# A change to a kernel

A Trainium2 kernel in raw Bass. Each change is traced through the code before it is run; then its result is given, and at the end why.

## The inputs

From the reference program:

~~~python
kernel_name = 'mk_decoder_postln_d1_seqx_r8_c1c582'
~~~

The reference program's inputs, by name, type and shape:

~~~text
x: float32 [16, 128, 128]
ctx_768: float32 [16, 128, 96]
L0_attn_Wq: float32 [128, 128]
L0_attn_Wk: float32 [128, 128]
L0_attn_Wv: float32 [128, 128]
L0_attn_Wo: float32 [128, 128]
L0_xattn_Wv: float32 [64, 128]
L0_xattn_bv: float32 [64]
L0_xattn_Wt: float32 [64, 96]
L0_xattn_bt: float32 [64]
L0_ffn_gate_w: float32 [128, 8]
L0_ffn_w1: float32 [8, 128, 512]
L0_ffn_b1: float32 [8, 512]
L0_ffn_w2: float32 [8, 512, 128]
L0_ffn_b2: float32 [8, 128]
~~~

## The kernel

This version passes the check below. Parts that the changes do not touch are left out, as marked.

~~~python
from contextlib import ExitStack
import concourse.bass as bass
from concourse import mybir
F32 = mybir.dt.float32
F16 = mybir.dt.float16
BF16 = mybir.dt.bfloat16
I32 = mybir.dt.int32
U32 = mybir.dt.uint32
ALU = mybir.AluOpType
ACT = mybir.ActivationFunctionType
AX_X = mybir.AxisListType.X
P = 128
HEADS, HD = 16, 8
EXPERTS, TOP = 8, 2
LN_EPS = 1e-5
# ... lines 16 to 18 left out
W1_SCALE = 16.0
def decoder_layer(nc, x, xT, ctxT, w_qkvT, w_oT, w_xvT, b_v, w_tT, b_t, gate_w, w1, b1T, w2, b2, out):
    T = x.shape[0]
    TILES = T // P
    PAIRS = TILES // 2
    CD, XH = ctxT.shape[0], w_tT.shape[1]
    FF = w1.shape[2]
    FC = FF // P
    ET = 2 * P
    SLOTS = TOP * T // ET + EXPERTS - 1
    RING = 4
# ... lines 30 to 33 left out
    RETURN, WEIGHT = P, P + 1
    ROW = P + 2
# ... lines 36 to 38 left out
    with ExitStack() as ctx:
        def sb(name, shape, dt=F32):
            return ctx.enter_context(nc.sbuf_tensor(name, shape, dt))
        def sem(name):
            return ctx.enter_context(nc.semaphore(name))
# ... lines 44 to 51 left out
        w1_raw = sb("w1_raw", [P, EXPERTS * FF])
        w1_hi = sb("w1_hi", [P, EXPERTS * FF], F16)
        w1_lo = sb("w1_lo", [P, EXPERTS * FF], F16)
# ... lines 55 to 57 left out
        ident = sb("ident", [P, P])
        ident16 = sb("ident16", [P, P], F16)
        upto = sb("upto", [P, P])
        before = sb("before", [P, P], BF16)
        ones = sb("ones", [P, P])
        ones16 = sb("ones16", [P, P], BF16)
        half = sb("half", [P, TILES])
        iota_e = sb("iota_e", [P, EXPERTS])
# ... lines 66 to 90 left out
        qn = sb("qn", [P, 2, P])
        prod = sb("prod", [P, 2, SCAN])
# ... lines 93 to 102 stand in the diff
        vsq = sb("vsq", [XH, 2 * P])
        vn2 = sb("vn2", [P, 2])
        ivn = sb("ivn", [P, 2])
        wcos = sb("wcos", [P, 2, P])
# ... lines 107 to 137 stand in the diff
        cup_i = sb("cup_i", [P, EXPERTS], I32)
# ... lines 139 to 153 left out
        xrow = cut_up(kv, ROW)
# ... lines 155 to 158 left out
        xeT = [sb(f"xeT{r}", [P, 2 * ET], F16) for r in range(2)]
# ... lines 160 to 171 left out
        QKV = ps[:, 0:2, :]
        CUM = [bank[2], bank[3]]
        TR, MM, DOT, GATE = bank[4], bank[5], bank[6], bank[7]
        HB = [[bank[2 * h + f // 2][:, f % 2 * ET:(f % 2 + 1) * ET] for f in range(FC)] for h in range(2)]
        XB = [bank[4], bank[5]]
        YB = [bank[6], bank[7]]
        ld_wqkv, ld_w, ld_ctx, ld_big, ld_w1 = sem("ld_wqkv"), sem("ld_w"), sem("ld_ctx"), sem("ld_big"), sem("ld_w1")
        ld_x = [sem(f"ld_x{p}") for p in range(2)]
        ld_xT = [sem(f"ld_xT{p}") for p in range(2)]
# ... lines 181 to 199 stand in the diff
        norm_in, st1_in, wcos_ok, r2_ok, st2_in, gate_in, row_in = (
# ... lines 201 to 218 stand in the diff
        out_dram = out.rearrange("(t p) d -> p t d", p=P)
        y_dram = y_rows[0:TOP * T, :].rearrange("(k t p) d -> p k t d", k=TOP, p=P)
# ... lines 221 to 238 left out
        def near(j, i, r, d):
# ... lines 240 to 245 stand in the diff
            eng.sem_inc(apart, 1)
        def at_least(eng, s, value):
            if not isinstance(value, int) or value > 0:
                eng.wait_ge(s, value)
# ... lines 250 to 256 left out
        def outer_operands(p, t, d0, ds):
            k = phi[p][:, t, P:2 * P].rearrange("p (h d o) -> p d h o", d=HD, o=1)[:, d0:d0 + ds, :, :]
            v = v_sb[:, t, :].rearrange("p (o h e) -> p o h e", o=1, e=HD)
            o = kv[:, t, d0 * P:(d0 + ds) * P].rearrange("p (d h e) -> p d h e", d=ds, e=HD)
            return k.broadcast_to([P, ds, HEADS, HD]), v.broadcast_to([P, ds, HEADS, HD]), o
# ... lines 262 to 268 left out
        def _(sp):
            def load_xT(n, p):
                at_least(sp, qkv_ps, n - 1)
                sp.dma_start(xT_sb[p][:, :], xT_dram[:, n, :]).then_inc(ld_xT[p], 16)
            def load_x(n, p):
                at_least(sp, y_read, n - 1)
# ... lines 275 to 281 stand in the diff
            load_xT(1, 1)
            load_x(0, 0)
            for dst, src in ((wo, w_oT), (wxv, w_xvT), (bv, b_v), (gw, gate_w)):
                sp.dma_start(dst[:, :], src).then_inc(ld_w, 16)
# ... lines 286 to 318 left out
        def _(pool):
# ... lines 320 to 338 left out
            pool.iota(returns[:, :, :], [[P, TILES], [T, TOP]], base=0, channel_multiplier=1).then_inc(consts, 1)
            pool.iota(iota_ei[:, :], [[1, EXPERTS]], base=0, channel_multiplier=0).then_inc(consts, 1)
            pool.iota(base_ei[:, :], [[CAP, EXPERTS]], base=0, channel_multiplier=0).then_inc(consts, 1)
            pool.iota(iota_ji[:, :], [[1, SLOTS]], base=0, channel_multiplier=0).then_inc(consts, 1)
# ... lines 343 to 420 stand in the diff
            pipeline(pool, step)
            def give_back(j, i, r):
                wait_apart(pool, (yw_ok, 2 * (j + 1)), (ridx_ok, j + 1))
# ... lines 424 to 439 left out
        def _(pe):
# ... lines 441 to 461 left out
            def project(n, p, h):
# ... lines 463 to 467 left out
                for t in range(2):
                    last = pe.matmul(QKV[:, t, 0:3 * P], xT_sb[p][:, t * P:(t + 1) * P], wqkv[:, :], start=True, stop=True)
                last.then_inc(qkv_ps, 1)
            def cum_k(n, p):
                if at(n, 0):
                    pe.wait_ge(consts, 8)
                pe.wait_ge(phi_ok, n + 1)
                pe.wait_ge(qkv_read, 3 * (n + 1))
                for t in range(2):
                    last = pe.matmul(QKV[:, t, 3 * P:4 * P], upto[:, :], phi[p][:, t, P:2 * P], start=True, stop=True)
# ... lines 478 to 485 stand in the diff
            def attend(m, t):
                pe.wait_ge(prod_ok, 4 * m + 2 * t + 2)
                at_least(pe, oT_ok, m)
                for d in range(HD):
                    last = pe.matmul(TR[:, t * P:(t + 1) * P], prod[:, t, d * P:(d + 1) * P], ident[:, :],
# ... lines 491 to 513 left out
            def cross_dots(m):
                pe.wait_ge(vT_ok, 2 * (m + 1))
                for t in range(2):
                    pe.matmul(DOT[:, 2 * P + t:2 * P + t + 1], vsq[:, t * P:(t + 1) * P], ones[0:XH, 0:1], start=True, stop=True)
                    last = pe.matmul(DOT[:, t * P:(t + 1) * P], vT[:, t * P:(t + 1) * P],
                                     tT[:, bass.ds(2 * P * m + t * P, P)], start=True, stop=True)
                last.then_inc(dot_ps, 1)
            def turn_x2(m, p):
                pe.wait_ge(x2_ok, 2 * (m + 1))
# ... lines 523 to 529 stand in the diff
                pe.wait_ge(pos_read, m + 1)
                for t in range(2):
                    last = pe.matmul(GATE[:, t * EXPERTS:(t + 1) * EXPERTS], x2T[:, t * P:(t + 1) * P], gw[:, :],
                                     start=True, stop=True)
                last.then_inc(gate_ps, 1)
            def positions(m, p):
                pe.wait_ge(member_ok, m + 1)
                pe.wait_ge(macc_ok, m + 1)
                for t in range(2):
# ... lines 539 to 542 left out
                    last = pe.matmul(o, ones16[:, :], macc[p][:, :], start=False, stop=True)
# ... lines 544 to 617 left out
            pe.wait_ge(w1hi_ok, EXPERTS)
            pe.wait_ge(w1lo_ok, EXPERTS)
            pe.wait_ge(ld_big, 16 * BIG_LOADS)
            pe.wait_ge(table_ok, 3)
# ... lines 622 to 632 stand in the diff
            def layer1(j, i, r, e):
                pe.wait_ge(xe_ok, j + 1)
                at_least(pe, g_ok, FC * (j - 1))
                for f in range(FC):
                    o = HB[r % 2][f]
                    hi = w1_hi[:, bass.ds(e * FF + f * P, P)]
                    pe.matmul(o, hi, xeT[r % 2][:, 0:ET], start=True, stop=False)
                    pe.matmul(o, hi, xeT[r % 2][:, ET:2 * ET], start=False, stop=False)
                    last = pe.matmul(o, w1_lo[:, bass.ds(e * FF + f * P, P)], xeT[r % 2][:, 0:ET], start=False, stop=True)
# ... lines 642 to 663 left out
        def _(act):
# ... lines 665 to 669 left out
            def ctx_out():
                act.wait_ge(ld_ctx, 16 * CTX_LOADS)
                for c in range(T // 512):
                    act.wait_ge(tproj, c + 1)
                    cols = slice(c * 512, (c + 1) * 512)
# ... lines 675 to 679 left out
            def ctx_row_out(c):
                act.wait_ge(itnrow_ps, c + 1)
                act.activation(itn_row[:, c * 512:(c + 1) * 512], [DOT, GATE][c % 2][:, :], ACT.Copy).then_inc(itnrow_ok, 1)
            def qkv_out(n):
                act.wait_ge(qkv_ps, n + 1)
                at_least(act, phi_ok, n)
# ... lines 686 to 704 stand in the diff
                act.activation(x1T[:, :], DOT[:, 0:2 * P], ACT.Copy).then_inc(x1T_ok, 1)
            def v_out(m):
                act.wait_ge(vT_ps, m + 1)
                at_least(act, dot_ps, m)
# ... lines 709 to 733 stand in the diff
                    act.activation(wcos[:, t, :], itn_row[:, bass.ds(2 * P * m + t * P, P)], ACT.Copy,
                                   scale=ivn[:, t:t + 1]).then_inc(wcos_ok, 1)
# ... lines 736 to 763 stand in the diff
                    return
                if s4:
# ... lines 766 to 779 stand in the diff
                    ctx_turned()
                    ctx_row_out(0)
                if s2:
# ... lines 783 to 798 left out
            act.wait_ge(table_ok, 1)
# ... lines 800 to 812 stand in the diff
                act.wait_ge(nmr3_ok, q + 1)
                act.wait_ge(rstd3_ok, q + 1)
                for t in range(t0, t1):
                    act.activation(o_sb[:, t, :], z[:, t, :], ACT.Identity, bias=nmr3[:, t:t + 1],
                                   scale=rstd3[:, t:t + 1]).then_inc(o_ok, 1)
        @block.vector
        def _(dve):
            def link(s, count, ins):
                ins.then_inc(s, 1)
                dve.wait_ge(s, count)
# ... lines 823 to 828 stand in the diff
                dve.tensor_copy(iota_e[:, :], iota_ei[:, :]).then_inc(vconsts, 1)
# ... lines 830 to 832 left out
            def ctx_norms_out():
                dve.wait_ge(tnorm, 1)
                dve.tensor_scalar(tn2[:, :], GATE[:, 0:TILES], TINY, None, ALU.max).then_inc(tn2_ok, 1)
            def features(n, p):
# ... lines 837 to 846 stand in the diff
                dve.tensor_tensor(qk[:, :, :], phi[p][:, :, 0:P], QKV[:, :, 3 * P:4 * P], ALU.mult).then_inc(kcum_read, 1)
            def norm_sum(n):
                dve.wait_ge(kcum_read, n + 1)
                dve.tensor_reduce(norm[:, :], qk[:, :, :].rearrange("p t (h d) -> p (t h) d", d=HD), AX_X,
# ... lines 851 to 874 left out
            def residual1(m, p, h):
                dve.wait_ge(y_ps, m + 1)
                dve.wait_ge(ld_x[p], 16 * (h + 1))
                at_least(dve, x1_ok, 2 * m)
                dve.tensor_tensor(r1[:, :, :], MM[:, 0:2 * P].rearrange("p (t d) -> p t d", t=2), x_sb[p][:, :, :],
                                  ALU.add).then_inc(y_read, 1)
# ... lines 881 to 895 stand in the diff
            def cosines(m):
# ... lines 897 to 900 left out
            def residual2(m, p):
                dve.wait_ge(dot_read, m + 1)
                dve.wait_ge(x1_ok, 2 * (m + 1))
                at_least(dve, x2_ok, 2 * m)
                dve.tensor_tensor(r2[p][:, :, :], ucos[:, :, :], x1[p][:, :, :], ALU.add).then_inc(r2_ok, 1)
# ... lines 906 to 972 stand in the diff
                dve.tensor_tensor(msum[:, :], member[p][:, 0, :], member[p][:, 1, :], ALU.add).then_inc(msum_ok, 1)
            def members_count(m, p):
                dve.wait_ge(msum_ok, m + 1)
                dve.tensor_tensor(macc[1 - p][:, :], macc[p][:, :], msum[:, :], ALU.add).then_inc(macc_ok, 1)
# ... lines 977 to 984 left out
            def row_pick(m):
                dve.wait_ge(pos_read, m + 2)
                dve.tensor_tensor(
                    placed[:, :, :].rearrange("p (t k) e -> p t k e", k=TOP),
# ... lines 989 to 1063 stand in the diff
                    more_constants()
                if s1:
                    q_dot_sum(n, p)
                if s4:
# ... lines 1068 to 1140 stand in the diff
            outer(0, 0, 0)
# ... lines 1142 to 1159 left out
            link(tsteps, 11, dve.scalar_tensor_tensor(out=row_j[:, :], in0=ej[:, :], scalar=float(CAP), in1=off_rows[:, :],
                                              op0=ALU.mult, op1=ALU.add))
            dve.tensor_copy(row_i[:, :], row_j[:, :]).then_inc(table_ok, 1)
            dve.tensor_scalar(e_i[:, :], ej[:, :], float(EXPERTS - 1), None, ALU.min).then_inc(table_ok, 1)
# ... lines 1164 to 1172 stand in the diff
                dve.tensor_copy(ridx[r][:, :], xrow[r][:, :, RETURN].bitcast(I32)).then_inc(ridx_ok, 1)
                dve.tensor_copy(wrow[r][:, :], xrow[r][:, :, WEIGHT]).then_inc(wrow_ok, 1)
# ... lines 1175 to 1255 left out
~~~

## The check

Each version is built for the chip and then run in the instruction-level simulator with its race detector on. The run must end, and the outputs must be finite and agree with the reference within bounds. A version can fail by a data race, a semaphore race, a deadlock, NaN or inf, wrong values, a read of memory that it has not written, or a refusal by the build. The simulator fills memory that was never written with NaN and refuses most reads of bytes that still belong to an earlier tile. The race detector takes semaphore waits and drains, with what follows from them, as order. Queue order serves between TensorE's matmuls and transposes, except in the row-tile case below; on another engine it does not order a compute instruction's write after an earlier compute instruction's read, whatever the distance. It also counts as data races, when nothing orders them, two engines on one PSUM bank and 32-partition quadrant, reads included; two matmuls from different row tiles of one tiling mode into one bank and quadrant; and two Pool instructions in which different Q7 cores both read or both write the same 16 partitions, the cores being counted from each operand's start partition. A wait on an engine's compute instruction covers its earlier compute instructions. Most reads of SBUF or PSUM bytes last written under another tensor's name are refused, padding included.

## Change 1, to the kernel above

~~~diff
--- before.py
+++ after.py
@@ -93,10 +93,10 @@
         oT = sb("oT", [P, 2 * P])
         r1 = sb("r1", [P, 2, P])
         st1 = sb("st1", [P, 2, 6])
-        mv1 = sb("mv1", [P, 2, 2])
-        ve1 = sb("ve1", [P, 2])
-        rstd1 = sb("rstd1", [P, 2])
-        nmr1 = sb("nmr1", [P, 2])
+        mv = sb("mv", [P, 4, 2])
+        ve = sb("ve", [P, 4])
+        rstd = sb("rstd", [P, 4])
+        nmr = sb("nmr", [P, 4])
         x1 = [sb(f"x1{p}", [P, 2, P]) for p in range(2)]
         x1T = sb("x1T", [P, 2 * P])
         vT = sb("vT", [XH, 2 * P])
@@ -107,31 +107,20 @@
         ucos = sb("ucos", [P, 2, P])
         r2 = [sb(f"r2{p}", [P, 2, P]) for p in range(2)]
         st2 = sb("st2", [P, 2, 6])
-        mv2 = [sb(f"mv2{p}", [P, 2, 2]) for p in range(2)]
-        ve2 = sb("ve2", [P, 2])
-        rstd2 = sb("rstd2", [P, 2])
-        nmr2 = sb("nmr2", [P, 2])
-        x2 = [sb(f"x2{p}", [P, 2, P]) for p in range(2)]
         x2_all = sb("x2_all", [P, TILES, P])
         x2T = sb("x2T", [P, 2 * P])
-        gmax = sb("gmax", [P, 2])
-        gdif = sb("gdif", [P, 2, EXPERTS])
-        gexp = sb("gexp", [P, 2, EXPERTS])
+        top8 = sb("top8", [P, 2, EXPERTS])
+        idx8 = sb("idx8", [P, 2, EXPERTS], U32)
+        gdif = sb("gdif", [P, 2])
+        share = sb("share", [P, 2, TOP])
         gsum = sb("gsum", [P, 2])
         rgsum = sb("rgsum", [P, 2])
-        score = sb("score", [P, 2, EXPERTS])
-        top8 = sb("top8", [P, 2, EXPERTS])
-        idx8 = sb("idx8", [P, 2, EXPERTS], U32)
-        wsum = sb("wsum", [P, 2])
-        rwsum = sb("rwsum", [P, 2])
-        chosen = sb("chosen", [P, 2, TOP])
         onehot = sb("onehot", [P, 2 * TOP, EXPERTS])
         member = [sb(f"member{p}", [P, 2, EXPERTS], BF16) for p in range(2)]
         macc = [sb(f"macc{p}", [P, EXPERTS], BF16) for p in range(2)]
         msum = sb("msum", [P, EXPERTS], BF16)
         place = sb("place", [P, 2, EXPERTS])
         placed = sb("placed", [P, 2 * TOP, EXPERTS])
-        rowf = sb("rowf", [P, 2 * TOP])
         rowi = [sb(f"rowi{p}", [P, 2 * TOP], I32) for p in range(2)]
         pay = [sb(f"pay{p}", [P, 2, TOP, ROW]) for p in range(2)]
         cnt_i = sb("cnt_i", [P, EXPERTS], I32)
@@ -181,19 +170,17 @@
         consts, vconsts = sem("consts"), sem("vconsts")
         tproj, tread, tnorm, tn2_ok, itn_ok, itnT_ps, itnT_ok, itnrow_ps, itnrow_ok = (
             sem(n) for n in ("tproj", "tread", "tnorm", "tn2_ok", "itn_ok", "itnT_ps", "itnT_ok", "itnrow_ps", "itnrow_ok"))
-        w1s_ok, w1hi_ok, w1lo_ok = sem("w1s_ok"), sem("w1hi_ok"), sem("w1lo_ok")
+        w1hi_ok, w1lo_ok = sem("w1hi_ok"), sem("w1lo_ok")
         qkv_ps, qkv_read, phi_ok, kv_ok, kcum_ps, kcum_read, qn_ok, cum_ps, prod_ok = (
             sem(n) for n in ("qkv_ps", "qkv_read", "phi_ok", "kv_ok", "kcum_ps", "kcum_read", "qn_ok", "cum_ps", "prod_ok"))
-        oT_ps, oT_ok, y_ps, y_read, mv1_ok, ve1_ok, rstd1_ok, nmr1_ok, x1_ok, x1T_ps, x1T_ok, vT_ps, vT_ok = (
-            sem(n) for n in ("oT_ps", "oT_ok", "y_ps", "y_read", "mv1_ok", "ve1_ok", "rstd1_ok", "nmr1_ok", "x1_ok", "x1T_ps",
-                             "x1T_ok", "vT_ps", "vT_ok"))
-        dot_ps, vn2_ok, ivn_ok, dot_read, mv2_ok, ve2_ok, rstd2_ok, nmr2_ok, x2_ok, x2T_ps, x2T_ok = (
-            sem(n) for n in ("dot_ps", "vn2_ok", "ivn_ok", "dot_read", "mv2_ok", "ve2_ok", "rstd2_ok", "nmr2_ok", "x2_ok",
-                             "x2T_ps", "x2T_ok"))
-        gate_ps, gdif_ok, gexp_ok, member_ok, macc_ok, pos_ps, pos_read, row_ok, hi_ok, low_ok = (
-            sem(n) for n in ("gate_ps", "gdif_ok", "gexp_ok", "member_ok", "macc_ok", "pos_ps", "pos_read", "row_ok", "hi_ok",
-                             "low_ok"))
-        apart, w_ok, msum_ok = sem("apart"), sem("w_ok"), sem("msum_ok")
+        oT_ps, oT_ok, y_ps, y_read, mv1_ok, mv2_ok, ve_ok, rstd_ok, nmr_ok, x1_ok, x1T_ps, x1T_ok, vT_ps, vT_ok = (
+            sem(n) for n in ("oT_ps", "oT_ok", "y_ps", "y_read", "mv1_ok", "mv2_ok", "ve_ok", "rstd_ok", "nmr_ok", "x1_ok",
+                             "x1T_ps", "x1T_ok", "vT_ps", "vT_ok"))
+        dot_ps, vn2_ok, ivn_ok, dot_read, x2_ok, x2T_ps, x2T_ok = (
+            sem(n) for n in ("dot_ps", "vn2_ok", "ivn_ok", "dot_read", "x2_ok", "x2T_ps", "x2T_ok"))
+        gate_ps, gdif_ok, gexp_ok, member_ok, macc_ok, pos_ps, pos_read, row_ok = (
+            sem(n) for n in ("gate_ps", "gdif_ok", "gexp_ok", "member_ok", "macc_ok", "pos_ps", "pos_read", "row_ok"))
+        apart, w_ok, msum_ok, share_ok = sem("apart"), sem("w_ok"), sem("msum_ok"), sem("share_ok")
         sent, returns_ok = sem("sent"), sem("returns_ok")
         kept = [sem(f"kept{p}") for p in range(2)]
         scattered = [sem(f"scattered{p}") for p in range(2)]
@@ -201,18 +188,18 @@
             sem(n) for n in ("norm_in", "st1_in", "wcos_ok", "r2_ok", "st2_in", "gate_in", "row_in"))
         cnt_ps, table_ok, tsteps, filled = sem("cnt_ps"), sem("table_ok"), sem("tsteps"), sem("filled")
         ld_row = [sem(f"ld_row{r}") for r in range(RING)]
-        xe_ps, xe_ok, ridx_ok, wrow_ok, h_ps, g_ok, y2_ps, y2_ok, yw_ok = (
-            sem(n) for n in ("xe_ps", "xe_ok", "ridx_ok", "wrow_ok", "h_ps", "g_ok", "y2_ps", "y2_ok", "yw_ok"))
+        xe_ps, xehi_ok, xe_ok, ridx_ok, wrow_ok, h_ps, g_ok, y2_ps, y2_ok, yw_ok = (
+            sem(n) for n in ("xe_ps", "xehi_ok", "xe_ok", "ridx_ok", "wrow_ok", "h_ps", "g_ok", "y2_ps", "y2_ok", "yw_ok"))
         returned = [sem(f"returned{r}") for r in range(RING)]
         GROUPS = [(0, 3), (3, 7), (7, 11), (11, 14), (14, TILES)]
         ld_y = [sem(f"ld_y{q}") for q in range(len(GROUPS))]
         POOL_GROUPS = (2, 3)
-        kv_pool = sem("kv_pool")
         z1_ok, z1_pool, z_ok = sem("z1_ok"), sem("z1_pool"), sem("z_ok")
         zsteps, mv3_ok, ve3_ok, rstd3_ok, nmr3_ok, o_ok, stored = (
             sem(n) for n in ("zsteps", "mv3_ok", "ve3_ok", "rstd3_ok", "nmr3_ok", "o_ok", "stored"))
         CONSTS = 16
         VCONSTS = 5
+        SPLIT_AT = {1: range(0, EXPERTS // 2), 2: range(EXPERTS // 2, EXPERTS)}
         W_LOADS, CTX_LOADS, BIG_LOADS = 4, 3, 3
         xT_dram = xT.rearrange("d (n c) -> d n c", c=2 * P)
         x_dram = x.rearrange("(n t p) d -> p n t d", t=2, p=P)
@@ -240,6 +227,8 @@
             return j + d, i + (r + d) // RING, (r + d) % RING
         def there(j):
             return not isinstance(j, int) or 0 <= j < SLOTS
+        def norm_events(n):
+            return n if not isinstance(n, int) or n < PAIRS else n + 1
         def wait_apart(eng, *pairs):
             for s, value in pairs:
                 at_least(eng, s, value)
@@ -275,7 +264,7 @@
                 sp.dma_start(x_sb[p][:, :, :], x_dram[:, n, :, :]).then_inc(ld_x[p], 16)
             def keep_x2(m, p):
                 sp.wait_ge(x2_ok, 2 * (m + 1))
-                sp.dma_start(x2_all[:, bass.ds(2 * m, 2), :], x2[p][:, :, :]).then_inc(kept[p], 16)
+                sp.dma_start(x2_all[:, bass.ds(2 * m, 2), :], pay[p][:, :, 0, 0:P]).then_inc(kept[p], 16)
             sp.sem_inc(kept[0], 16)
             sp.sem_inc(kept[1], 16)
             load_xT(0, 0)
@@ -343,78 +332,53 @@
             def inverse_norms():
                 pool.wait_ge(tn2_ok, 1)
                 pool.tensor_tensor(itn[:, :], tn2[:, :], half[:, :], ALU.pow).then_inc(itn_ok, 1)
-            def rstd1_of(m):
-                wait_apart(pool, (mv1_ok, 2 * (m + 1)), (nmr1_ok, m), (x1_ok, 2 * m))
-                pool.tensor_scalar(ve1[:, :], mv1[:, :, 1], LN_EPS, None, ALU.add).then_inc(ve1_ok, 1)
-                pool.wait_ge(ve1_ok, m + 1)
-                pool.tensor_tensor(rstd1[:, :], ve1[:, :], half[:, 0:2], ALU.pow).then_inc(rstd1_ok, 1)
+            def rstd_of(n, first, second):
+                lo, hi = 0 if first else 2, 4 if second else 2
+                k = norm_events(n) if second else n
+                if first:
+                    pool.wait_ge(mv1_ok, 2 * n)
+                if second:
+                    pool.wait_ge(mv2_ok, 2 * (n - 1))
+                wait_apart(pool, (nmr_ok, k - 1), (x1_ok, 2 * (n - 1)), (x2_ok, 2 * (n - 2)))
+                pool.tensor_scalar(ve[:, lo:hi], mv[:, lo:hi, 1], LN_EPS, None, ALU.add).then_inc(ve_ok, 1)
+                pool.wait_ge(ve_ok, k)
+                pool.tensor_tensor(rstd[:, lo:hi], ve[:, lo:hi], half[:, 0:hi - lo], ALU.pow).then_inc(rstd_ok, 1)
             def ivn_of(m):
                 pool.wait_ge(vn2_ok, m + 1)
                 pool.tensor_tensor(ivn[:, :], vn2[:, :], half[:, 0:2], ALU.pow).then_inc(ivn_ok, 1)
-            def outer_rest(n, p):
-                pool.wait_ge(qkv_read, 3 * n + 3)
-                pool.wait_ge(phi_ok, n + 1)
-                at_least(pool, cum_ps, 4 * n)
-                k, v, o = outer_operands(p, 1, HD // 2, HD // 2)
-                pool.tensor_tensor(o, k, v, ALU.mult).then_inc(kv_pool, 1)
-            def rstd2_of(m, p):
-                wait_apart(pool, (mv2_ok, 2 * (m + 1)), (nmr2_ok, m), (x2_ok, 2 * m))
-                pool.tensor_scalar(ve2[:, :], mv2[p][:, :, 1], LN_EPS, None, ALU.add).then_inc(ve2_ok, 1)
-                pool.wait_ge(ve2_ok, m + 1)
-                pool.tensor_tensor(rstd2[:, :], ve2[:, :], half[:, 0:2], ALU.pow).then_inc(rstd2_ok, 1)
-            def low_half(m, p):
-                pool.wait_ge(hi_ok, 2 * (m + 1))
-                rows16 = pay[p][:, :, :, 0:P].bitcast(F16)
-                both = x2[p][:, :, :].rearrange("p t (o d) -> p t o d", o=1).broadcast_to([P, 2, TOP, P])
-                pool.tensor_tensor(rows16[:, :, :, P:2 * P], both, rows16[:, :, :, 0:P], ALU.subtract).then_inc(low_ok, 1)
             def sent_before(m, p, h):
                 pool.wait_ge(scattered[1 - p], 16 * (2 * TOP * (h + p) + 1 - p))
                 pool.sem_inc(sent, 1)
             def scatter(m, p, tiles=(0, 1)):
-                wait_apart(pool, (row_ok, m + 1), (returns_ok, m + 1), (w_ok, m + 1), (low_ok, m + 1))
+                wait_apart(pool, (row_ok, m + 1), (returns_ok, m + 1), (w_ok, m + 1), (x2_ok, 2 * (m + 1)))
                 for c in range(TOP * tiles[0], TOP * (tiles[-1] + 1)):
                     pool.indirect_dma_start(x_rows, bass.IndirectOffsetOnAxis(ap=rowi[p][:, c:c + 1], axis=0),
                                             pay[p][:, c // TOP, c % TOP, :], None).then_inc(scattered[p], 16)
-            def low_w1(e):
-                cols = bass.ds(e * FF, FF)
-                pool.wait_ge(w1hi_ok, e + 1)
-                pool.tensor_tensor(w1_lo[:, cols], w1_raw[:, cols], w1_hi[:, cols], ALU.subtract).then_inc(w1lo_ok, 1)
             pool.wait_ge(consts, CONSTS)
             pool.dma_start(x_rows[EXPERTS * CAP:, :].rearrange("(r p) c -> p r c", p=P),
                            padding[:, EXPERTS * ET // P:, :]).then_inc(scattered[1], 16)
             pool.sem_inc(sent, 1)
             def step(n, p, h, s0, s1, s2, s3, s4):
                 if at(n, PAIRS):
-                    low_half(n - 3, 1 - p)
-                    rstd1_of(n - 1)
+                    rstd_of(n, True, False)
                     ivn_of(n - 2)
                     sent_before(n - 3, 1 - p, h - 2 + p)
                     scatter(n - 3, 1 - p, [0])
-                    rstd2_of(n - 2, p)
+                    rstd_of(n, False, True)
                     return
                 if at(n, PAIRS + 1):
                     ivn_of(n - 2)
                     scatter(n - 4, p, [1])
-                    low_half(n - 3, 1 - p)
-                    rstd2_of(n - 2, p)
-                    low_w1(n - 2)
+                    rstd_of(n, False, True)
                     sent_before(n - 3, 1 - p, h - 2 + p)
                     scatter(n - 3, 1 - p)
                     return
                 if at(n, 1):
                     inverse_norms()
-                if s4:
-                    low_half(n - 3, 1 - p)
                 if s3:
                     ivn_of(n - 2)
-                if s1:
-                    outer_rest(n, p)
                 if s2:
-                    low_w1(n - 1)
-                if s3:
-                    rstd2_of(n - 2, p)
-                if s2:
-                    rstd1_of(n - 1)
+                    rstd_of(n, s2, s3)
                 if s4:
                     sent_before(n - 3, 1 - p, h - 2 + p)
                     scatter(n - 3, 1 - p)
@@ -478,8 +442,6 @@
                 last.then_inc(kcum_ps, 1)
             def cum_kv(n, u):
                 pe.wait_ge(kv_ok, 2 * n + u // 2 + 1)
-                if u == 3:
-                    pe.wait_ge(kv_pool, n + 1)
                 at_least(pe, prod_ok, 4 * n + u - 1)
                 pe.matmul(CUM[u % 2][:, :], upto[:, :], kv[:, u // 2, (u % 2) * 512:(u % 2 + 1) * 512],
                           start=True, stop=True).then_inc(cum_ps, 1)
@@ -523,7 +485,7 @@
                 pe.wait_ge(vT_ok, 2 * PAIRS if isinstance(m, int) and m >= PAIRS - 2 else 2 * (m + 1))
                 pe.wait_ge(y_read, min(m + 2, PAIRS) if isinstance(m, int) else m + 2)
                 for t in range(2):
-                    last = pe.transpose(MM[:, t * P:(t + 1) * P], x2[p][:, t, :], ident[:, :])
+                    last = pe.transpose(MM[:, t * P:(t + 1) * P], pay[p][:, t, 0, 0:P], ident[:, :])
                 last.then_inc(x2T_ps, 1)
             def gate(m):
                 pe.wait_ge(x2T_ok, m + 1)
@@ -622,11 +584,8 @@
             def turn_rows(j, i, r):
                 pe.wait_ge(ld_row[r], 16 * (i + 1))
                 at_least(pe, xe_ok, j - 1)
-                for c in range(2):
-                    for t in range(2):
-                        half_row = xrow[r][:, t, 0:P].bitcast(F16)[:, c * P:(c + 1) * P]
-                        last = pe.transpose(XB[r % 2][:, (2 * c + t) * P // 2:(2 * c + t + 1) * P // 2].bitcast(F16),
-                                            half_row, ident16[:, :])
+                for t in range(2):
+                    last = pe.transpose(XB[r % 2][:, t * P:(t + 1) * P], xrow[r][:, t, 0:P], ident[:, :])
                 last.then_inc(xe_ps, 1)
             def expert_of(j):
                 return pe.value_load(e_i[0:1, bass.ds(j, 1)], min_val=0, max_val=EXPERTS - 1)
@@ -686,19 +645,18 @@
                 act.activation(e_qk[:, :, :], QKV[:, :, 0:2 * P], ACT.Exp).then_inc(qkv_read, 1)
                 act.activation(r_qk[:, :, :], QKV[:, :, 0:2 * P], ACT.Relu).then_inc(qkv_read, 1)
                 at_least(act, kv_ok, 2 * n)
-                at_least(act, kv_pool, n)
                 act.activation(v_sb[:, :, :], QKV[:, :, 2 * P:3 * P], ACT.Copy).then_inc(qkv_read, 1)
             def oT_out(m):
                 act.wait_ge(oT_ps, 2 * (m + 1))
                 at_least(act, y_ps, m)
                 act.activation(oT[:, :], TR[:, 0:2 * P], ACT.Copy).then_inc(oT_ok, 1)
             def norm1(m, p):
-                act.wait_ge(nmr1_ok, m + 1)
-                act.wait_ge(rstd1_ok, m + 1)
+                act.wait_ge(nmr_ok, m + 1)
+                act.wait_ge(rstd_ok, m + 1)
                 at_least(act, r2_ok, m - 1)
                 for t in range(2):
-                    act.activation(x1[p][:, t, :], r1[:, t, :], ACT.Identity, bias=nmr1[:, t:t + 1],
-                                   scale=rstd1[:, t:t + 1]).then_inc(x1_ok, 1)
+                    act.activation(x1[p][:, t, :], r1[:, t, :], ACT.Identity, bias=nmr[:, t:t + 1],
+                                   scale=rstd[:, t:t + 1]).then_inc(x1_ok, 1)
             def x1T_out(m):
                 act.wait_ge(x1T_ps, m + 1)
                 at_least(act, vT_ps, m)
@@ -709,25 +667,22 @@
                 act.activation(vT[:, :], MM[0:XH, 0:2 * P], ACT.Identity, bias=bv[:, :]).then_inc(vT_ok, 1)
                 act.activation(vsq[:, :], MM[0:XH, 0:2 * P], ACT.Square, bias=bv[:, :]).then_inc(vT_ok, 1)
             def norm2(m, p, i):
-                act.wait_ge(nmr2_ok, m + 1)
-                act.wait_ge(rstd2_ok, m + 1)
+                k = m + 2 if not isinstance(m, int) or m < PAIRS - 2 else m + 3
+                act.wait_ge(nmr_ok, k)
+                act.wait_ge(rstd_ok, k)
                 act.wait_ge(kept[p], 16 * (i + 1))
-                for t in range(2):
-                    act.activation(x2[p][:, t, :], r2[p][:, t, :], ACT.Identity, bias=nmr2[:, t:t + 1],
-                                   scale=rstd2[:, t:t + 1]).then_inc(x2_ok, 1)
+                act.wait_ge(sent, m + 1)
+                for t in range(2):
+                    act.activation(pay[p][:, t, :, 0:P],
+                                   r2[p][:, t, :].rearrange("p (a c) -> p a c", a=1).broadcast_to([P, TOP, P]),
+                                   ACT.Identity, bias=nmr[:, 2 + t:3 + t], scale=rstd[:, 2 + t:3 + t]).then_inc(x2_ok, 1)
             def x2T_out(m):
                 act.wait_ge(x2T_ps, m + 1)
                 act.activation(x2T[:, :], MM[:, 0:2 * P], ACT.Copy).then_inc(x2T_ok, 1)
-            def high_half(m, p):
-                act.wait_ge(x2_ok, 2 * (m + 1))
-                act.wait_ge(sent, m + 1)
-                for t in range(2):
-                    act.activation(pay[p][:, t, :, 0:P // 2].bitcast(F16),
-                                   x2[p][:, t, :].rearrange("p (a c) -> p a c", a=1).broadcast_to([P, TOP, P]),
-                                   ACT.Copy).then_inc(hi_ok, 1)
             def gate_exp(m):
                 act.wait_ge(gdif_ok, m + 1)
-                act.activation(gexp[:, :, :], gdif[:, :, :], ACT.Exp).then_inc(gexp_ok, 1)
+                at_least(act, w_ok, m)
+                act.activation(share[:, :, 1], gdif[:, :], ACT.Exp).then_inc(gexp_ok, 1)
             def cosine_scale(m):
                 act.wait_ge(ivn_ok, m + 1)
                 for t in range(2):
@@ -736,28 +691,23 @@
             def high_w1(e):
                 if at(e, 0):
                     act.wait_ge(ld_w1, 16)
-                cols = bass.ds(e * FF, FF)
-                act.activation(w1_raw[:, cols], w1_raw[:, cols], ACT.Copy, scale=W1_SCALE).then_inc(w1s_ok, 1)
-                act.wait_ge(w1s_ok, e + 1)
-                act.activation(w1_hi[:, cols], w1_raw[:, cols], ACT.Copy).then_inc(w1hi_ok, 1)
+                cols = slice(e * FF, (e + 1) * FF)
+                act.activation(w1_hi[:, cols], w1_raw[:, cols], ACT.Copy, scale=W1_SCALE).then_inc(w1hi_ok, 1)
             def step(n, p, h, s0, s1, s2, s3, s4):
                 if at(n, PAIRS):
                     x2T_out(n - 3)
                     x1T_out(n - 2)
-                    high_half(n - 3, 1 - p)
                     oT_out(n - 1)
+                    v_out(n - 2)
                     gate_exp(n - 3)
-                    v_out(n - 2)
                     norm1(n - 1, 1 - p)
                     cosine_scale(n - 2)
-                    high_w1(n - 1)
                     x1T_out(n - 1)
                     v_out(n - 1)
                     norm2(n - 2, p, h - 1)
                     return
                 if at(n, PAIRS + 1):
                     x2T_out(n - 3)
-                    high_half(n - 3, 1 - p)
                     cosine_scale(n - 2)
                     gate_exp(n - 3)
                     norm2(n - 2, p, h - 1)
@@ -766,14 +716,12 @@
                     x2T_out(n - 3)
                 if s3:
                     x1T_out(n - 2)
-                if s4:
-                    high_half(n - 3, 1 - p)
-                if s3:
                     v_out(n - 2)
                 if s4:
                     gate_exp(n - 3)
-                if s2:
-                    high_w1(n - 1)
+                if isinstance(n, int) and n in SPLIT_AT:
+                    for e in SPLIT_AT[n]:
+                        high_w1(e)
                 if s3:
                     cosine_scale(n - 2)
                 if at(n, 1):
@@ -800,13 +748,20 @@
             pad_experts(act, range(1, EXPERTS, 2))
             act.wait_ge(table_ok, 3)
             act.wait_ge(ld_big, 16 * BIG_LOADS)
+            def take_high(j, i, r):
+                act.wait_ge(xe_ps, j + 1)
+                at_least(act, h_ps, j - 1)
+                act.activation(xeT[r % 2][:, 0:ET], XB[r % 2][:, 0:ET], ACT.Copy).then_inc(xehi_ok, 1)
             def gelu(j, i, r):
+                if there(j + 1):
+                    take_high(*near(j, i, r, 1))
                 e = act.value_load(e_i[0:1, bass.ds(j, 1)], min_val=0, max_val=EXPERTS - 1)
                 act.wait_ge(h_ps, j + 1)
                 at_least(act, y2_ps, j - 1)
                 for f in range(FC):
                     act.activation(g_sb[r % 2][:, f * ET:(f + 1) * ET], HB[r % 2][f], ACT.Gelu,
                                    bias=b1_sb[:, bass.ds(e * FC + f, 1)], scale=1.0 / W1_SCALE).then_inc(g_ok, 1)
+            take_high(0, 0, 0)
             expert_tiles(act, gelu)
             load_results(act, 1)
             for q, (t0, t1) in enumerate(GROUPS):
@@ -823,6 +778,8 @@
             dve.memset(ones16[:, :], 1.0).then_inc(vconsts, 1)
             dve.sem_inc(pos_read, 1)
             dve.memset(macc[0][:, :], 0.0).then_inc(macc_ok, 1)
+            dve.memset(share[:, :, :], 1.0).then_inc(share_ok, 1)
+            dve.wait_ge(share_ok, 1)
             def more_constants():
                 dve.wait_ge(consts, CONSTS)
                 dve.tensor_copy(ident16[:, :], ident[:, :]).then_inc(vconsts, 1)
@@ -837,10 +794,10 @@
                 dve.wait_ge(qkv_read, 3 * n + 2)
                 dve.scalar_tensor_tensor(out=phi[p][:, :, :], in0=e_qk[:, :, :], scalar=1.0, in1=r_qk[:, :, :],
                                          op0=ALU.min, op1=ALU.add).then_inc(phi_ok, 1)
-            def outer(n, p, t, parts=1):
+            def outer(n, p, t):
                 dve.wait_ge(qkv_read, 3 * n + 3)
                 dve.wait_ge(phi_ok, n + 1)
-                k, v, o = outer_operands(p, t, 0, HD // parts)
+                k, v, o = outer_operands(p, t, 0, HD)
                 dve.tensor_tensor(o, k, v, ALU.mult).then_inc(kv_ok, 1)
             def q_dot_sum(n, p):
                 dve.wait_ge(kcum_ps, n + 1)
@@ -881,15 +838,24 @@
             def stats1(m, t):
                 dve.wait_ge(y_read, m + 1)
                 dve.bn_stats(st1[:, t, :], r1[:, t, :]).then_inc(st1_in, 1)
-            def moments1(m):
-                wait_apart(dve, (st1_in, 2 * (m + 1)), (ve1_ok, m))
-                for t in range(2):
-                    dve.bn_aggr(mv1[:, t, :], st1[:, t, :]).then_inc(mv1_ok, 1)
-            def shift1(m):
-                dve.wait_ge(rstd1_ok, m + 1)
-                dve.wait_ge(mv1_ok, 2 * (m + 1))
-                dve.scalar_tensor_tensor(out=nmr1[:, :], in0=mv1[:, :, 0], scalar=-1.0, in1=rstd1[:, :],
-                                         op0=ALU.mult, op1=ALU.mult).then_inc(nmr1_ok, 1)
+            def moments1(n):
+                wait_apart(dve, (st1_in, 2 * n), (ve_ok, n - 1))
+                for t in range(2):
+                    dve.bn_aggr(mv[:, t, :], st1[:, t, :]).then_inc(mv1_ok, 1)
+            def shifts(n, first, second):
+                lo, hi = 0 if first else 2, 4 if second else 2
+                dve.wait_ge(rstd_ok, norm_events(n) if second else n)
+                if first:
+                    dve.wait_ge(mv1_ok, 2 * n)
+                if second:
+                    dve.wait_ge(mv2_ok, 2 * (n - 1))
+                dve.scalar_tensor_tensor(out=nmr[:, lo:hi], in0=mv[:, lo:hi, 0], scalar=-1.0, in1=rstd[:, lo:hi],
+                                         op0=ALU.mult, op1=ALU.mult).then_inc(nmr_ok, 1)
+            def split_w1(e):
+                cols = slice(e * FF, (e + 1) * FF)
+                dve.wait_ge(w1hi_ok, e + 1)
+                dve.scalar_tensor_tensor(out=w1_lo[:, cols], in0=w1_raw[:, cols], scalar=W1_SCALE, in1=w1_hi[:, cols],
+                                         op0=ALU.mult, op1=ALU.subtract).then_inc(w1lo_ok, 1)
             def cross_norm(m):
                 dve.wait_ge(dot_ps, m + 1)
                 dve.tensor_scalar(vn2[:, :], DOT[:, 2 * P:2 * P + 2], TINY, None, ALU.max).then_inc(vn2_ok, 1)
@@ -906,67 +872,42 @@
             def stats2(m, p, t):
                 dve.wait_ge(r2_ok, m + 1)
                 dve.bn_stats(st2[:, t, :], r2[p][:, t, :]).then_inc(st2_in, 1)
-            def moments2(m, p):
-                wait_apart(dve, (st2_in, 2 * (m + 1)), (ve2_ok, m))
-                for t in range(2):
-                    dve.bn_aggr(mv2[p][:, t, :], st2[:, t, :]).then_inc(mv2_ok, 1)
-            def shift2(m, p):
-                dve.wait_ge(rstd2_ok, m + 1)
-                dve.wait_ge(mv2_ok, 2 * (m + 1))
-                at_least(dve, x2_ok, 2 * m)
-                dve.scalar_tensor_tensor(out=nmr2[:, :], in0=mv2[p][:, :, 0], scalar=-1.0, in1=rstd2[:, :],
-                                         op0=ALU.mult, op1=ALU.mult).then_inc(nmr2_ok, 1)
-            def over_experts(a):
-                return a[:, :].rearrange("p (t o) -> p t o", o=1).broadcast_to([P, 2, EXPERTS])
-            logits = GATE[:, 0:2 * EXPERTS].rearrange("p (t e) -> p t e", t=2)
-            G = 12
-            def gate_max(m):
-                dve.wait_ge(gate_ps, m + 1)
-                dve.tensor_reduce(gmax[:, :], logits, AX_X, ALU.max).then_inc(gate_in, 1)
-            def gate_shift(m):
-                dve.wait_ge(gate_in, G * m + 1)
-                dve.tensor_tensor(gdif[:, :, :], logits, over_experts(gmax), ALU.subtract).then_inc(gdif_ok, 1)
+            def moments2(n):
+                wait_apart(dve, (st2_in, 2 * (n - 1)), (ve_ok, norm_events(n) - 1))
+                for t in range(2):
+                    dve.bn_aggr(mv[:, 2 + t, :], st2[:, t, :]).then_inc(mv2_ok, 1)
+            G = 7
+            def gate_top(m):
+                wait_apart(dve, (gate_ps, m + 1))
+                for t in range(2):
+                    dve.max(top8[:, t, :], GATE[:, t * EXPERTS:(t + 1) * EXPERTS]).then_inc(gate_in, 1)
+            def gate_gap(m):
+                wait_apart(dve, (gate_in, G * m + 2))
+                dve.tensor_tensor(gdif[:, :], top8[:, :, 1], top8[:, :, 0], ALU.subtract).then_inc(gdif_ok, 1)
+            def gate_index(m):
+                for t in range(2):
+                    dve.max_index(idx8[:, t, :], top8[:, t, :], GATE[:, t * EXPERTS:(t + 1) * EXPERTS]).then_inc(gate_in, 1)
+            def gate_onehot(m):
+                dve.wait_ge(gate_in, G * m + 4)
+                dve.tensor_tensor(
+                    onehot[:, :, :].rearrange("p (t k) e -> p t k e", k=TOP),
+                    iota_e[:, :].rearrange("p (a b e) -> p a b e", a=1, b=1).broadcast_to([P, 2, TOP, EXPERTS]),
+                    idx8[:, :, 0:TOP].rearrange("p t (k o) -> p t k o", o=1).broadcast_to([P, 2, TOP, EXPERTS]),
+                    ALU.is_equal).then_inc(gate_in, 1)
             def gate_sum(m):
                 dve.wait_ge(gexp_ok, m + 1)
-                dve.tensor_reduce(gsum[:, :], gexp[:, :, :], AX_X, ALU.add).then_inc(gate_in, 1)
+                dve.tensor_tensor(gsum[:, :], share[:, :, 0], share[:, :, 1], ALU.add).then_inc(gate_in, 1)
             def gate_inverse(m):
-                dve.wait_ge(gate_in, G * m + 2)
+                dve.wait_ge(gate_in, G * m + 6)
                 dve.reciprocal(rgsum[:, :], gsum[:, :]).then_inc(gate_in, 1)
-            def gate_scores(m):
-                dve.wait_ge(gate_in, G * m + 3)
-                dve.tensor_tensor(score[:, :, :], gexp[:, :, :], over_experts(rgsum), ALU.mult).then_inc(gate_in, 1)
-            def gate_top(m):
-                wait_apart(dve, (gate_in, G * m + 4))
-                for t in range(2):
-                    dve.max(top8[:, t, :], score[:, t, :]).then_inc(gate_in, 1)
-            def gate_index(m):
-                wait_apart(dve, (gate_in, G * m + 6))
-                for t in range(2):
-                    dve.max_index(idx8[:, t, :], top8[:, t, :], score[:, t, :]).then_inc(gate_in, 1)
-            def gate_chosen(m):
-                dve.wait_ge(gate_in, G * m + 8)
-                dve.tensor_copy(chosen[:, :, :], idx8[:, :, 0:TOP]).then_inc(gate_in, 1)
-            def gate_weight_sum(m):
-                dve.wait_ge(gate_in, G * m + 6)
-                dve.tensor_tensor(wsum[:, :], top8[:, :, 0], top8[:, :, 1], ALU.add).then_inc(gate_in, 1)
-            def gate_onehot(m):
-                dve.wait_ge(gate_in, G * m + 9)
-                dve.tensor_tensor(
-                    onehot[:, :, :],
-                    iota_e[:, :].rearrange("p (o e) -> p o e", o=1).broadcast_to([P, 2 * TOP, EXPERTS]),
-                    chosen[:, :, :].rearrange("p t (k o) -> p (t k) o", o=1).broadcast_to([P, 2 * TOP, EXPERTS]),
-                    ALU.is_equal).then_inc(gate_in, 1)
-            def gate_weight_inverse(m):
-                dve.wait_ge(gate_in, G * m + 10)
-                dve.reciprocal(rwsum[:, :], wsum[:, :]).then_inc(gate_in, 1)
             def gate_members(m, p):
-                dve.wait_ge(gate_in, G * m + 11)
+                dve.wait_ge(gate_in, G * m + 5)
                 hot = onehot[:, :, :].rearrange("p (t k) e -> p t k e", k=TOP)
                 dve.tensor_tensor(member[p][:, :, :], hot[:, :, 0, :], hot[:, :, 1, :], ALU.add).then_inc(member_ok, 1)
             def gate_weights(m, p):
-                dve.wait_ge(gate_in, G * m + 12)
-                dve.tensor_tensor(pay[p][:, :, :, WEIGHT], top8[:, :, 0:TOP],
-                                  rwsum[:, :].rearrange("p (t o) -> p t o", o=1).broadcast_to([P, 2, TOP]),
+                dve.wait_ge(gate_in, G * m + 7)
+                dve.tensor_tensor(pay[p][:, :, :, WEIGHT], share[:, :, :],
+                                  rgsum[:, :].rearrange("p (t o) -> p t o", o=1).broadcast_to([P, 2, TOP]),
                                   ALU.mult).then_inc(w_ok, 1)
             def members_sum(m, p):
                 dve.wait_ge(member_ok, m + 1)
@@ -989,75 +930,61 @@
                     onehot[:, :, :].rearrange("p (t k) e -> p t k e", k=TOP),
                     place[:, :, :].rearrange("p t (o e) -> p t o e", o=1).broadcast_to([P, 2, TOP, EXPERTS]),
                     ALU.mult).then_inc(row_in, 1)
-            def row_sum(m):
-                dve.wait_ge(row_in, 2 * m + 1)
-                dve.tensor_reduce(rowf[:, :], placed[:, :, :], AX_X, ALU.add).then_inc(row_in, 1)
             def row_index(m, p):
-                dve.wait_ge(row_in, 2 * m + 2)
-                dve.tensor_copy(rowi[p][:, :], rowf[:, :]).then_inc(row_ok, 1)
+                dve.wait_ge(row_in, m + 1)
+                with nc.allow_low_precision(reason="row numbers are whole and below 2**24"):
+                    dve.tensor_reduce(rowi[p][:, :], placed[:, :, :], AX_X, ALU.add).then_inc(row_ok, 1)
             def step(n, p, h, s0, s1, s2, s3, s4):
                 m2, m3, m4 = n - 1, n - 2, n - 3
                 if at(n, PAIRS):
                     return_rows(m4, 1 - p)
-                    gate_max(m4)
-                    gate_shift(m4)
-                    residual1(m2, 1 - p, h - 1 + p)
-                    gate_sum(m4)
-                    stats1(m2, 0)
-                    gate_inverse(m4)
-                    stats1(m2, 1)
-                    gate_scores(m4)
-                    moments1(m2)
                     gate_top(m4)
+                    gate_gap(m4)
                     gate_index(m4)
-                    gate_chosen(m4)
-                    gate_weight_sum(m4)
-                    shift1(m2)
                     gate_onehot(m4)
-                    gate_weight_inverse(m4)
                     gate_members(m4, 1 - p)
-                    gate_weights(m4, 1 - p)
                     members_sum(m4, 1 - p)
                     members_count(m4, 1 - p)
-                    cross_norm(m3)
+                    residual1(m2, 1 - p, h - 1 + p)
+                    stats1(m2, 0)
+                    stats1(m2, 1)
+                    moments1(n)
+                    gate_sum(m4)
+                    gate_inverse(m4)
+                    gate_weights(m4, 1 - p)
                     row_base(m4)
                     row_pick(m4)
-                    row_sum(m4)
                     row_index(m4, 1 - p)
+                    shifts(n, True, False)
+                    cross_norm(m3)
                     cosines(m3)
                     residual2(m3, p)
                     stats2(m3, p, 0)
                     stats2(m3, p, 1)
-                    moments2(m3, p)
-                    shift2(m3, p)
+                    moments2(n)
+                    shifts(n, False, True)
                     return
                 if at(n, PAIRS + 1):
                     cross_norm(m3)
                     return_rows(m4, 1 - p)
                     cosines(m3)
                     residual2(m3, p)
-                    gate_max(m4)
                     stats2(m3, p, 0)
-                    gate_shift(m4)
                     stats2(m3, p, 1)
+                    moments2(n)
+                    gate_top(m4)
+                    gate_gap(m4)
+                    gate_index(m4)
+                    gate_onehot(m4)
+                    gate_members(m4, 1 - p)
+                    members_sum(m4, 1 - p)
+                    shifts(n, False, True)
+                    members_count(m4, 1 - p)
                     gate_sum(m4)
-                    moments2(m3, p)
                     gate_inverse(m4)
-                    gate_scores(m4)
-                    gate_top(m4)
-                    gate_index(m4)
-                    gate_chosen(m4)
-                    shift2(m3, p)
-                    gate_weight_sum(m4)
-                    gate_onehot(m4)
-                    gate_weight_inverse(m4)
-                    gate_members(m4, 1 - p)
                     gate_weights(m4, 1 - p)
-                    members_sum(m4, 1 - p)
-                    members_count(m4, 1 - p)
                     row_base(m4)
                     row_pick(m4)
-                    row_sum(m4)
                     row_index(m4, 1 - p)
                     return
                 if at(n, 1):
@@ -1068,73 +995,55 @@
                     return_rows(m4, 1 - p)
                 if s1:
                     norm_sum(n)
-                    outer(n, p, 1, 2)
+                    outer(n, p, 1)
                     norm_floor(n)
                     norm_inverse(n)
                     normalize_q(n, p)
                     weigh(n, 0)
                 if s4:
-                    gate_max(m4)
-                    gate_shift(m4)
+                    gate_top(m4)
+                    gate_gap(m4)
+                    gate_index(m4)
                 if s1:
                     weigh(n, 1)
                 if at(n, 0):
                     ctx_norms_out()
-                if s4:
-                    gate_sum(m4)
                 if s3:
                     cross_norm(m3)
                 if s4:
+                    gate_onehot(m4)
+                    gate_members(m4, 1 - p)
+                    members_sum(m4, 1 - p)
+                    members_count(m4, 1 - p)
+                    gate_sum(m4)
                     gate_inverse(m4)
-                    gate_scores(m4)
-                    gate_top(m4)
-                    gate_index(m4)
-                    gate_chosen(m4)
-                    gate_weight_sum(m4)
-                    gate_onehot(m4)
+                    gate_weights(m4, 1 - p)
+                if isinstance(n, int) and n in SPLIT_AT:
+                    for e in SPLIT_AT[n]:
+                        split_w1(e)
                 if s3:
                     cosines(m3)
-                if s4:
-                    gate_weight_inverse(m4)
-                if s3:
                     residual2(m3, p)
-                if s4:
-                    gate_members(m4, 1 - p)
-                if s3:
                     stats2(m3, p, 0)
                     stats2(m3, p, 1)
-                if s4:
-                    gate_weights(m4, 1 - p)
-                    members_sum(m4, 1 - p)
-                if s3:
-                    moments2(m3, p)
-                if s4:
-                    members_count(m4, 1 - p)
+                    moments2(n)
                 if s2:
                     residual1(m2, 1 - p, h - 1 + p)
+                    stats1(m2, 0)
+                    stats1(m2, 1)
+                    moments1(n)
                 if s4:
                     row_base(m4)
-                if s2:
-                    stats1(m2, 0)
-                    stats1(m2, 1)
-                if s4:
                     row_pick(m4)
-                if s2:
-                    moments1(m2)
+                    row_index(m4, 1 - p)
                 if s0:
                     features(n + 1, 1 - p)
-                if s3:
-                    shift2(m3, p)
                 if s1:
                     weigh(n, 2)
-                if s4:
-                    row_sum(m4)
                 if s2:
-                    shift1(m2)
+                    shifts(n, s2, s3)
                 if s1:
                     weigh(n, 3)
-                if s4:
-                    row_index(m4, 1 - p)
                 if s0:
                     outer(n + 1, 1 - p, 0)
             features(0, 0)
@@ -1164,9 +1073,9 @@
             dve.wait_ge(table_ok, 3)
             dve.wait_ge(ld_big, 16 * BIG_LOADS)
             def take(j, i, r):
-                dve.wait_ge(xe_ps, j + 1)
-                at_least(dve, h_ps, j - 1)
-                dve.tensor_copy(xeT[r % 2][:, :], XB[r % 2][:, 0:ET].bitcast(F16)).then_inc(xe_ok, 1)
+                dve.wait_ge(xehi_ok, j + 1)
+                dve.tensor_tensor(xeT[r % 2][:, ET:2 * ET], XB[r % 2][:, 0:ET], xeT[r % 2][:, 0:ET],
+                                  ALU.subtract).then_inc(xe_ok, 1)
             def take_returns(j, i, r):
                 dve.wait_ge(ld_row[r], 16 * (i + 1))
                 at_least(dve, returned[r], 2 * 16 * i)
~~~

### Trace

1. Hunks in order.
   - Buffers: `mv1/ve1/rstd1/nmr1` and the `2` forms merge into `mv [P,4,2]`, `ve`, `rstd`, `nmr [P,4]`. `x2`, the score chain and `rowf` go, and `share` comes.
   - Semaphores: merged `ve_ok/rstd_ok/nmr_ok`, new `share_ok`, `xehi_ok`; dropped `kv_pool`, `hi_ok`, `low_ok`, `w1s_ok`.
   - `norm_events` numbers the merged events. SP `keep_x2` reads `pay`.
   - Pool: `rstd_of` replaces two helpers; `outer_rest`, `low_half`, `low_w1` go.
   - PE: `cum_kv` loses a wait, `turn_x2` reads `pay`, `turn_rows` transposes fp32.
   - ACT: `norm2` writes `pay`, `gate_exp` writes `share`, `high_w1` moves to steps 1 and 2, `take_high` is added.
   - DVE: merged shifts, `split_w1`, a shorter gate (G = 7), a reduce straight into `rowi`, a new order, and `take` as a subtraction.

2. Event numbers. `rstd_of(n, s2, s3)` runs once for each n = 1..PAIRS-1, giving counts 1..PAIRS-1. Step PAIRS gives PAIRS (first), then `norm_events(PAIRS)` = PAIRS+1. Step PAIRS+1 gives PAIRS+2. `norm1(m)` waits m+1 = n, and at PAIRS that is PAIRS. `norm2(m)` waits m+2 = n; m = PAIRS-2 waits PAIRS+1; m = PAIRS-1 waits PAIRS+2. `mv1_ok` 2n and `mv2_ok` 2(n-1) match moments starting at steps 1 and 2. All agree.

3. Are shared statistics overwritten early? `rstd_of(n)` waits `(nmr_ok, k - 1), (x1_ok, 2 * (n - 1)), (x2_ok, 2 * (n - 2))`: the DVE shift, `norm1(n-2)` and `norm2(n-3)` are finished. `shifts(n)` writes `nmr` behind `rstd_ok`, which carries those waits. `moments1(n)` overwrites `mv`; Pool's reads are covered by `ve_ok n-1`. The DVE's own read in `shifts(n-1)` is covered by `st1_in 2n`, posted by later DVE instructions. `moments2` has `st2_in` and `norm_events(n) - 1` (PAIRS at step PAIRS, PAIRS+1 afterwards). `ve` is rewritten only after `nmr_ok k-1`, which follows the earlier pow.

4. Does the merged event close a cycle? `rstd_of(n)` needs `mv2`, hence `r2`, `cosines`, `wcos`, and `ivn_of(n-2)`, placed before it on Pool. ACT runs `cosine_scale` before the hidden norm section. DVE does `moments2`, `moments1`, then `features`, `weigh(n, 2)`, `shifts`; the old `shift1` also stood after `weigh(n, 2)`. `norm2(n-2)` now waits for the later shift; `turn_x2` waits `y_read m+2`, which fits use in the next step. PE's step body is not printed, so this remains a small uncertainty.

5. `norm2` into `pay`. It waits `sent m+1`: one initial increment plus `sent_before(0..m-1)`. `sent_before(m-1)` runs in Pool step m+2 after `rstd_of`, and waits for the other parity's scatters, those of m-2, issued one step earlier. Pool does not need `norm2(m)` before that increment, so nothing circles. The DMA reader of the same bytes is covered by `kept[p]`. PE's `turn_x2(m-2)` precedes gate, member, row and scatter of m-2, hence `sent`. The scatter itself waits `x2_ok 2(m+1)`, `w_ok`, `row_ok`, `returns_ok`, so all 130 columns are written. `gate_weights` writes only column WEIGHT and follows `gexp_ok`; `return_rows` is unprinted.

6. Gate counts: max 2, index 4, onehot 5, sum 6, inverse 7, in every branch. Waits +2, +4, +5, +6, +7 match. `top8` is rewritten behind `gate_ps m+1`, for which PE waited `pos_read m+1`, posted by `row_base(m-1)` after all gate reads. `onehot` is read by `row_pick(m-1)`; `row_index(m-1)` waited for its increment. `placed` read by `row_index(m-1)` is covered when `row_pick(m)` waits `pos_read m+2`. `share[:, :, 1]` is rewritten after `w_ok m`; its memset is ordered by `share_ok` before `gdif_ok`. `gdif` is safe through `gexp_ok`.

7. Could PE's positions hit GATE while `max_index` reads it? `gate_onehot` waits +4, then members post `member_ok`, on which `positions` waits. Each `max_index` has one PSUM input; the Trainium skill's PSUM page limits tensor inputs from PSUM to one and excepts this pair anyway. U32 indices against fp32 iota convert on load. Values: exp(l1-l0)/(1+exp(l1-l0)) equals the renormalised pair of softmax scores.

8. `row_index`: one `row_in` per m, wait m+1. Fp32 sums of whole numbers into int32, wrapped in `allow_low_precision`. Exact.

9. `outer(n, p, 1)` now writes all of `kv[:, 1]`. PE `cum_kv(n-1, 3)` read it; `weigh(n-1, 3)` uses that result and precedes `outer` on DVE. Its body is hidden, but it reads CUM. `kv_ok` stays 2 per n, and ACT's rewrite of `v_sb` waits `kv_ok 2n`, now covering the whole product.

10. W1 split. Flags are static, with s4 false at n = 1 and 2, so those steps must be ints: 4 + 4 experts, both counts 8. `split_w1` waits `w1hi_ok e+1`; ACT waits `ld_w1`. lo = 16·raw - hi, as before. Before `split_w1(0)` DVE has already posted `outer(1,1)`, so ACT's qkv waits are served.

11. Expert rows. The fp32 transpose fills XB columns 0:256 of 512 with fp32 operands throughout. ACT `take_high(j)` waits `xe_ps j+1` and `h_ps j-1`, so `layer1(j-2)` is done with `xeT`. DVE follows `xehi_ok`, so ACT and DVE are not in the bank together, and the `xeT` fp16 read is ordered. PE rewrites XB after `xe_ok j-1`. The subtraction has one PSUM input and an SBUF output. `layer1` waits `xe_ok j+1`, implying ACT's half.

12. Deadlock there? `gelu(j)` first takes j+1, needing `turn_rows(j+1)` (needs `xe_ok j`) and `layer1(j-1)`. Only a PE order placing `turn_rows(j+1)` after `layer2(j)` would circle; the order is unprinted. `there(j + 1)` stops the last trip if that trip is static; the driver is also hidden.

13. Step PAIRS on DVE: `shifts(n, True, False)` precedes `cross_norm`, and Pool has `rstd_of` before `ivn_of`; ACT has `norm1` before `cosine_scale`. `gate_exp` now follows `v_out(n-2)`, and DVE asks for it only after `residual1`. Consistent.

14. No fault follows from the printed lines. The riskiest new access is `norm2` writing `pay[p]` directly, closed by `act.wait_ge(sent, m + 1)` with `kept[p]`. The remaining risk is a deadlock through hidden queue orders. The forecast is a pass.

Verdict before the run: it passes the check (chance of passing: 80 in 100).

### Result

The version passed the check. It also gave the right result on a Trainium2 chip.

## Why change 1 passed

A near version failed with a data race:

~~~text
RaceCondition: Single-core race (core 0)
READ(ve) without proper synchronization with prior op WRITE(ve) which is Pool instruction #69, but this READ is only synchronized with Pool instructions through #66.
Prior Instruction I-632 :  PL TensorScalarPtr out=[dt.float32@ve_set+2:[[4, 128], [1, 2]]] in=[dt.float32@mv_set+5:[[8, 128], [2, 2]], 0.00001] op0=AluOpType.add reverse0=False op1=AluOpType.bypass reverse1=False apply_transpose=False is_tensor_scalar_addr=False is_scalar_tensor_tensor=False is_tensor_tensor_scan=False negate_second_output=False  update:S[ve_ok]++1
[cut]
~~~

From that version to this one:

~~~diff
--- before.py
+++ after.py
@@ -229,5 +229,5 @@
             return not isinstance(j, int) or 0 <= j < SLOTS
         def norm_events(n):
-            return n if not isinstance(n, int) or n <= PAIRS else n + 1
+            return n if not isinstance(n, int) or n < PAIRS else n + 1
         def wait_apart(eng, *pairs):
             for s, value in pairs:
@@ -879,5 +879,5 @@
             G = 7
             def gate_top(m):
-                dve.wait_ge(gate_ps, m + 1)
+                wait_apart(dve, (gate_ps, m + 1))
                 for t in range(2):
                     dve.max(top8[:, t, :], GATE[:, t * EXPERTS:(t + 1) * EXPERTS]).then_inc(gate_in, 1)
~~~

The easiest place to break is step `PAIRS`, the one step where `rstd_of` runs twice: `rstd_of(n, True, False)`, then `rstd_of(n, False, True)`. Each call raises `ve_ok` once and then waits `pool.wait_ge(ve_ok, k)` before the pow reads `ve[:, lo:hi]`. The first call is event `PAIRS`, the second `PAIRS`+1. `return n if not isinstance(n, int) or n < PAIRS else n + 1` gives the second call `k` = `PAIRS`+1, so the pow waits for its own add.

With `n <= PAIRS`, the near version gave `k` = `PAIRS`, a value the first call had already reached. Its message fits: the write that was not waited for is `ve_set+2:[[4, 128], [1, 2]]`, columns 2 and 3, Pool instruction #69, while the READ was synchronized only through #66. The message does not print the reader, but only the pow in `rstd_of` reads `ve`, and only the second call of step `PAIRS` has a wait that its own add is not needed to meet. The other line that differs, in `gate_top`, is on the Vector engine and does not touch `ve`. Step `PAIRS`+1 gives `PAIRS`+2 in both versions.

The same numbering serves `shifts` (`rstd_ok`) and `moments2` (`ve_ok`), and matches `norm2`'s `m + 3` for `PAIRS`-2 and later. The rule, from the check text and the message, is that Pool queue order does not make an earlier write visible to a later read; a wait on that write's own increment does.

The trace in hindsight. The forecast was right. Step 2 decided it: it counted the second event of step `PAIRS` as `PAIRS`+1 and the next as `PAIRS`+2. It did not apply the number to `pool.wait_ge(ve_ok, k)` by name, the wait that the near version broke; step 3 only covered the overwrites.

Step 5 is false in one case: scatters of m-2 "issued one step earlier". For m = `PAIRS`-1, tile 1 of that scatter is issued by `scatter(n - 4, p, [1])` in step `PAIRS`+1, the same step as `sent_before`, and ahead of it.

Steps 4, 5, 9 and 12 leaned on left-out lines: PE's order, `return_rows`, `weigh` and the tile driver. The result settles the deadlock doubts of steps 4 and 12 for this version.

To carry over. When two per-step semaphore events are merged into one counter, recount the value in the steps where they run separately, and check that each wait that guards a read of what an event wrote names that event and not the one before it.
